# A change to a kernel

A Trainium2 kernel in raw Bass. Each change is traced through the code before it is run; then its result is given, and at the end why.

## The inputs

From the reference program:

~~~python
kernel_name = 'mk_adj_resnorm_d4_adj_r2_6266d7'
~~~

The reference program's inputs, by name, type and shape:

~~~text
x: float32 [64, 128, 256]
adj: float32 [128, 128]
L0_gnn_w3_w: float32 [256, 512]
L0_gnn_w3_b: float32 [256]
L0_gnn_u3_w: float32 [256, 256]
L0_gnn_u3_b: float32 [256]
L0_gnn_w4_w: float32 [256, 512]
L0_gnn_w4_b: float32 [256]
L0_gnn_w5_w: float32 [256, 512]
L0_gnn_w5_b: float32 [256]
L0_gnn_u5_w: float32 [256, 256]
L0_gnn_u5_b: float32 [256]
L1_gnn_Wq: float32 [256, 256]
L1_gnn_Wk: float32 [256, 256]
L1_gnn_Wv: float32 [256, 256]
L2_gnn_w_qkv: float32 [256, 768]
L2_gnn_w_proj: float32 [256, 256]
L2_gnn_b_proj: float32 [256]
L2_gnn_ln_gamma: float32 [256]
L2_gnn_ln_beta: float32 [256]
L3_gnn_W: float32 [256, 256]
L3_gnn_a: float32 [512, 1]
L3_gnn_beta: float32 [1]
~~~

## The kernel

This version passes the check below. Parts that the changes do not touch are left out, as marked.

~~~python
import concourse.bass as bass
from concourse import mybir
from contextlib import ExitStack
F32 = mybir.dt.float32
F16 = mybir.dt.float16
ALU = mybir.AluOpType
ACT = mybir.ActivationFunctionType
AX = mybir.AxisListType
B, N, D, H = 64, 128, 256, 8
P = 128
GB = 4
NG = B // GB
T = GB * N
KC = D // P
HD = D // H
HC = P // HD
ITERS = 3
EPS = 1e-5
# ... lines 19 to 22 left out
GRU_STEPS = ("spread", "keep", "reset", "gated", "fresh", "update", "candidate", "blend", "state", "nodes")
def gru_steps(more):
    out = []
    for it in range(ITERS):
        for s in GRU_STEPS:
# ... lines 28 to 37 stand in the diff
    t += [("score", 0), ("score", 1), ("score", 2), ("score", 3)]
    for b in range(GB):
# ... lines 40 to 63 stand in the diff
        self.per_group, self.step = per_group, step
        self.base = base
    def setup(self, eng):
        eng.sem_inc(self.sem, self.base)
    def at(self, g, k):
        return (g * self.per_group + k) * self.step + self.base
def build(nc, x, adj, w3_w, w3_b, u3_w, u3_b, w4_w, w4_b, w5_w, w5_b, u5_w, u5_b, Wq, Wk, Wv,
          w_qkv, w_proj, b_proj, ln_gamma, ln_beta, W3l, a3l, beta3l, out):
    ctx = ExitStack()
    with ctx:
        def sb(name, shape, dt=F32):
            return ctx.enter_context(nc.sbuf_tensor(name, shape, dt))
        def hilo(name, shape):
            return sb(name + "_hi", shape, F16), sb(name + "_lo", shape, F16)
        def sig(name, per_group, step=1, base=0):
            return Signal(ctx, nc, name, per_group, step, base)
# ... lines 80 to 82 left out
        half = sb("half", [P, 6 * GB])
        gru_bias = sb("gru_bias", [P, 3, KC])
# ... lines 85 to 89 left out
        WR, WZR, WH = hilo("WR", [P, KC, D]), hilo("WZR", [P, KC, D]), hilo("WH", [P, KC, D])
        UG, UH = hilo("UG", [P, KC, D]), hilo("UH", [P, KC, D])
        WQK, WV1 = hilo("WQK", [P, KC, D]), hilo("WV1", [P, KC, D])
        WQ2, WK2, WV2 = hilo("WQ2", [P, KC, D]), hilo("WK2", [P, KC, D]), hilo("WV2", [P, KC, D])
        WP2, WG = hilo("WP2", [P, KC, D]), hilo("WG", [P, KC, D + 2])
        x_in = sb("x_in", [P, GB, D])
        x_keep = sb("x_keep", [P, GB, D])
        hT = sb("hT", [P, KC, T])
        xT = sb("xT", [P, KC, T])
        hTs, hNs = hilo("hTs", [P, KC, T]), hilo("hNs", [P, GB, D])
# ... lines 100 to 110 stand in the diff
        u1 = sb("u1", [P, GB, D])
        junk = sb("junk", [P, N])
        norm2 = sb("norm2", [P, GB])
        q2s, k2s = hilo("q2s", [P, KC, T]), hilo("k2s", [P, KC, T])
        v2s = hilo("v2s", [P, GB, D])
        qst, kst = sb("qst", [3 * HD, H, T], F16), sb("kst", [3 * HD, H, T], F16)
        sm = sb("sm", [P, 2, HC * N])
        nmax = sb("nmax", [P, 2 * GB, HC])
        rsum = sb("rsum", [P, 2 * GB, HC])
        rinv = sb("rinv", [P, 2 * GB, HC])
# ... lines 121 to 139 stand in the diff
        def bank(name):
# ... lines 141 to 148 stand in the diff
        x_kept = sig("x_kept", 1)
        xT_ps, hT0 = sig("xT_ps", KC), sig("hT0", KC)
        hT_hi, hT_lo = sig("hT_hi", KC * ITERS), sig("hT_lo", KC * ITERS)
        hN_hi, hN_lo = sig("hN_hi", 2 * ITERS), sig("hN_lo", 2 * ITERS)
        a_ps, a_hi, a_lo = sig("a_ps", 6), sig("a_hi", 6), sig("a_lo", 6)
        r_ps, r_t, rh_f, rh_hi, rh_lo = (sig(n, 6) for n in ("r_ps", "r_t", "rh_f", "rh_hi", "rh_lo"))
# ... lines 155 to 164 stand in the diff
        q2_hi, q2_lo, k2_hi, k2_lo, v2_hi, v2_lo = (sig(n, 2) for n in
                                                    ("q2_hi", "q2_lo", "k2_hi", "k2_lo", "v2_hi", "v2_lo"))
        stacked = sig("stacked", 6 * HC, 16)
        sm_f, nmax_f, ex_f = sig("sm_f", 8), sig("nmax_f", 8), sig("ex_f", 8)
        pT_hi, pT_lo = sig("pT_hi", 8), sig("pT_lo", 8)
        rinv_f, o_f = sig("rinv_f", GB), sig("o_f", GB)
        oT_hi, oT_lo, proj_f = sig("oT_hi", 2), sig("oT_lo", 2), sig("proj_f", 2)
        base_f, baseo_f, y2_f = sig("base_f", 1), sig("baseo_f", 1), sig("y2_f", 1)
        h3_f, h3_hi, h3_lo, bh_f = sig("h3_f", GB), sig("h3_hi", 1), sig("h3_lo", 1), sig("bh_f", 1)
        presum_f, edge_f, enmax_f, eex_f, erinv_f = (sig("presum_f", 1), sig("edge_f", 2), sig("enmax_f", 1),
                                                    sig("eex_f", 1), sig("erinv_f", 1))
        a3_hi, a3_lo, g3_f, m3_f, e3_f, p3_f, y3_f = (sig("a3_hi", 1), sig("a3_lo", 1), sig("g3_f", GB, base=GB),
# ... lines 177 to 186 stand in the diff
        for b in range(GB):
            FREED["out1", b], FREED["head_out", b], FREED["h3", b] = (n2_f, b + 1), (o_f, b + 1), (h3_f, b + 1)
        for s in range(2 * GB):
# ... lines 190 to 200 stand in the diff
            eng.sem_inc(passed.sem, 1)
        stage = {}
        def staged(name, home, cols):
            stage[name] = home.rearrange("p a b -> p (a b)")[:, 0:KC * cols].rearrange("p (k d) -> p k d", k=KC)
# ... lines 205 to 212 stand in the diff
        wr_f, wzr_f, wh_f = o_n[:, 0:2, :], proj_o[:, 0:2, :], base2[:, 0:2, :]
        wa_f = sb("wa_f", [P, KC, 2])
        wa_t = ln_g[:, :, :]
# ... lines 216 to 220 left out
        WN = [(WQ2, qkv_home[:, :, 0:D], W_SCALE * HD ** -0.5), (WK2, qkv_home[:, :, D:2 * D], W_SCALE),
              (WV2, qkv_home[:, :, 2 * D:3 * D], W_SCALE), (WP2, stage["wp"], W_SCALE),
              ((WG[0][:, :, 0:D], WG[1][:, :, 0:D]), stage["wg"], W_SCALE),
              ((WG[0][:, :, D:D + 2], WG[1][:, :, D:D + 2]), wa_f, W_SCALE)]
        block = ctx.enter_context(nc.Block())
# ... lines 226 to 245 stand in the diff
            nc_dma += [(dst, src.rearrange("(k p) d -> p k d", p=P)) for dst, src in LOADS]
            nc_dma += [(qkv_home, w_qkv.rearrange("(k p) d -> p k d", p=P))]
# ... lines 248 to 253 left out
            with nc.allow_non_contiguous_dma("biases, one element per partition"):
# ... lines 255 to 257 left out
                for dst, src in nc_dma:
                    sp.dma_start(dst, src).then_inc(w_in.sem, 16)
            def load_x(g, first=False):
                if not first:
                    wait(sp, x_kept, g - 1, 1)
                    wait(sp, xT_ps, g - 1, KC)
                    wait(sp, hN_lo, g - 1, 2)
                sp.dma_start(x_in[:, :, :], x_of(g, x)).then_inc(x_loaded.sem, 16)
            def stack(g):
                for j in range(HC):
                    for dst, src, parts, lo_done in ((qst, q2s, (0, 0, 1), q2_lo), (kst, k2s, (0, 1, 0), k2_lo)):
                        if j == 0:
                            wait(sp, lo_done, g, 2)
                        for r, part in enumerate(parts):
# ... lines 272 to 289 stand in the diff
            pool.memset(ident[:, :], 0.0).then_inc(consts.sem, 1)
            pool.memset(half[:, :], -0.5).then_inc(consts.sem, 1)
# ... lines 292 to 295 left out
            def gru(step, it, g):
                k0 = KC * it
                h = xT if it == 0 else hT
                if step == "next_x":
                    for p in range(2):
                        ps = slice(2 * p, 2 * p + 2)
                        wait(pool, hN_hi, g + 1, p + 1)
                        pool.tensor_tensor(hNs[1][:, ps, :], x_in[:, ps, :], hNs[0][:, ps, :], ALU.subtract)\
                            .then_inc(hN_lo.sem, 1)
                    for c in range(KC):
                        wait(pool, hT_hi, g + 1, c + 1)
                        wait(pool, hT0, g + 1, c + 1)
                        pool.tensor_tensor(hTs[1][:, c, :], xT[:, c, :], hTs[0][:, c, :], ALU.subtract)\
                            .then_inc(hT_lo.sem, 1)
                if step == "gated":
                    for c in range(KC):
                        wait(pool, rh_hi, g, k0 + c + 1)
                        pool.tensor_tensor(rhs_[1][:, c, :], rh2[:, c, :], rhs_[0][:, c, :], ALU.subtract)\
                            .then_inc(rh_lo.sem, 1)
                if step == "candidate":
                    for c in range(KC):
                        wait(pool, c_t, g, k0 + c + 1)
                        pool.tensor_tensor(diff[:, c, :], cand[:, c, :], h[:, c, :], ALU.subtract)\
                            .then_inc(d_f.sem, 1)
                if step == "state" and it + 1 < ITERS:
                    for c in range(KC):
                        wait(pool, hT_hi, g, k0 + KC + c + 1)
                        pool.tensor_tensor(hTs[1][:, c, :], hT[:, c, :], hTs[0][:, c, :], ALU.subtract)\
# ... lines 324 to 335 stand in the diff
                                       vr[0][:, :, D:D + N], ALU.subtract).then_inc(rm_lo.sem, 1)
# ... lines 337 to 348 stand in the diff
                    wait(pool, h3_hi, g, 1)
                    pool.tensor_tensor(h3s[1][:, :, :], h3f[:, :, 0:D], h3s[0][:, :, :], ALU.subtract)\
                        .then_inc(h3_lo.sem, 1)
                    pool.tensor_scalar(bh[:, :, :], h3f[:, :, 0:D], beta_b[:, 0:1], 0.0, ALU.mult, ALU.add)\
                        .then_inc(bh_f.sem, 1)
                if step == "elu":
                    wait(pool, relu_f, g, 1)
                    pool.tensor_tensor(bh[:, :, :], bh[:, :, :], xs[2][:, :, :], ALU.add).then_inc(p3_f.sem, 1)
# ... lines 357 to 360 left out
        def _(pe):
            def mm3(dst, lhsT, rhs, first, last, again=False):
                pe.matmul(dst, lhsT[0], rhs[0], start=first, stop=False, skip_group_check=again)
                pe.matmul(dst, lhsT[0], rhs[1], start=False, stop=False, skip_group_check=again)
                return pe.matmul(dst, lhsT[1], rhs[0], start=False, stop=last, skip_group_check=again)
            def pair(t, *idx):
                return t[0][idx], t[1][idx]
            def project(dst, w, c, act, first, last, again=False):
                for k in range(KC):
                    r = mm3(dst, pair(w, slice(None), k, slice(c * P, (c + 1) * P)), pair(act, slice(None), k),
                            first and k == 0, last and k == KC - 1, again)
                return r
# ... lines 373 to 399 left out
            def gru(step, it, g):
                k0 = KC * it
# ... lines 402 to 408 stand in the diff
                        r.then_inc(xT_ps.sem, 1)
                if step == "spread":
                    if it == 0 and not (isinstance(g, int) and g == 0):
                        wait(pe, y0, g - 1, 2)
                    wait(pe, hN_lo, g, k0 + 2)
# ... lines 414 to 420 left out
                if step == "keep":
                    wait(pe, hT_lo, g, k0 + 2)
                    for c in range(KC):
                        project(SG[c][:, :], UG, c, hTs, True, False)
                if step == "reset":
                    wait(pe, a_lo, g, k0 + 2)
                    for c in range(KC):
# ... lines 428 to 434 stand in the diff
                        project(SG[c][:, :], WZR, c, aTs, False, True, again=True).then_inc(z_ps.sem, 1)
# ... lines 436 to 442 stand in the diff
                    for c in range(KC):
                        wait(pe, h_new, g, k0 + c + 1)
                        for b in range(GB):
                            r = pe.transpose(SA[b // 2][:, (b % 2) * D + c * P:(b % 2) * D + (c + 1) * P],
                                             hT[:, c, b * N:(b + 1) * N], ident[:, :])
# ... lines 448 to 459 stand in the diff
                free_bank(step, k, g)
# ... lines 461 to 467 stand in the diff
                    wait(pe, x_lo, g, 2 if step == "q1T" else 4)
                    r = project(t[:, :], dict(q1T=WQK, q2T=WQ2, k2T=WK2)[step], k, xTs, True, True)
# ... lines 470 to 508 left out
                elif step == "proj":
                    wait(pe, oT_lo, g, 2)
                    for b in range(2):
                        bb = 2 * k + b
                        for kk in range(KC):
# ... lines 514 to 522 stand in the diff
                    for b in range(GB):
                        r = pe.transpose(t[:, b * N:(b + 1) * N],
                                         h3f[:, b, D + 1:D + 2].broadcast_to([P, P]), ident[:, :])
                elif step == "attT":
                    wait(pe, eex_f, g, 1)
                    for b in range(GB):
                        r = pe.transpose(t[:, b * N:(b + 1) * N], eex[:, b * N:(b + 1) * N], ident[:, :])
                elif step == "out3":
                    wait(pe, a3_lo, g, 1)
                    wait(pe, h3_lo, g, 1)
# ... lines 533 to 539 stand in the diff
            def scaled(dst, src_, scale, done):
                act.activation(dst, src_, ACT.Copy, scale=scale).then_inc(done.sem, 1)
            for i, (dst, _, scale, cols) in enumerate(WT):
# ... lines 543 to 552 left out
            def gru(step, it, g):
                k0 = KC * it
                if step == "next_x":
                    if not (isinstance(g, int) and g == -1):
                        wait(act, a_ps, g, KC * ITERS)
# ... lines 558 to 561 left out
                    for c in range(KC):
                        wait(act, xT_ps, g + 1, c + 1)
                        act.activation(hTs[0][:, c, :], SA[c][:, :], ACT.Copy).then_inc(hT_hi.sem, 1)
                    for c in range(KC):
                        act.activation(xT[:, c, :], SA[c][:, :], ACT.Copy).then_inc(hT0.sem, 1)
# ... lines 567 to 570 left out
                if step == "spread":
                    for c in range(KC):
                        wait(act, a_ps, g, k0 + c + 1)
                        scaled(aTs[0][:, c, :], SA[c][:, :], 1 / ADJ_SCALE, a_hi)
                if step == "reset":
                    for c in range(KC):
                        wait(act, r_ps, g, k0 + c + 1)
                        act.activation(t_reset[:, c, :], SG[c][:, :], ACT.Tanh, bias=gru_bias[:, 0, c:c + 1],
                                       scale=0.5 / W_SCALE).then_inc(r_t.sem, 1)
                if step == "update":
                    for c in range(KC):
                        wait(act, z_ps, g, k0 + c + 1)
                        act.activation(t_update[:, c, :], SG[c][:, :], ACT.Tanh, bias=gru_bias[:, 1, c:c + 1],
                                       scale=0.5 / W_SCALE).then_inc(z_t.sem, 1)
# ... lines 585 to 591 stand in the diff
                        wait(act, h_new, g, k0 + c + 1)
                        act.activation(hTs[0][:, c, :], hT[:, c, :], ACT.Copy).then_inc(hT_hi.sem, 1)
                if step == "nodes" and it + 1 < ITERS:
                    for p in range(2):
                        wait(act, hN_ps, g, k0 + p + 1)
                        act.activation(hNs[0][:, 2 * p:2 * p + 2, :], SA[p][:, :].rearrange("p (b d) -> p b d", b=2),
                                       ACT.Copy).then_inc(hN_hi.sem, 1)
            def tail(step, k, g):
                if step in ("head_out", "proj", "out3"):
                    return
                if (step, k) in TILE:
                    t = tile(step, k)
# ... lines 604 to 611 stand in the diff
                    scaled(vr[0][:, pairs, 0:D], t[:, :].rearrange("p (b d) -> p b d", b=2), 1 / W_SCALE, v1_hi)
                elif step == "rel":
                    wait(act, rm_f, g, 1)
                    scaled(vr[0][:, :, D:D + N], rm[:, :].rearrange("p (b n) -> p b n", b=GB), 1.0, rm_hi)
                elif step == "out1":
                    act.activation(u1[:, k, :], t[:, 0:D], ACT.Copy).then_inc(u1_f.sem, 1)
# ... lines 618 to 623 left out
                elif step == "score":
                    wait(act, nmax_f, g, k + 1)
                    for j in range(HC):
                        r = act.activation(ex[:, k % 4, j * N:(j + 1) * N], sm[:, k % 2, j * N:(j + 1) * N], ACT.Exp,
                                           bias=nmax[:, k, j:j + 1], accum_out=rsum[:, k, j:j + 1])
# ... lines 629 to 637 left out
                elif step == "edge":
                    wait(act, h3_f, g, GB)
                    for b in range(GB):
                        r = act.activation(presum[:, b * N:(b + 1) * N], t[:, b * N:(b + 1) * N], ACT.Identity,
                                           bias=h3f[:, b, D:D + 1])
                    r.then_inc(presum_f.sem, 1)
                elif step == "edge_soft":
                    wait(act, enmax_f, g, 1)
                    for b in range(GB):
                        r = act.activation(eex[:, b * N:(b + 1) * N], edge[:, b * N:(b + 1) * N], ACT.Exp,
                                           bias=enmax[:, b:b + 1], accum_out=ersum[:, b:b + 1])
# ... lines 649 to 651 left out
                elif step == "elu":
                    wait(act, g3_f, g, GB)
                    act.activation(bh[:, :, :], g3[:, :, :], ACT.Relu).then_inc(relu_f.sem, 1)
                    wait(act, m3_f, g, 1)
                    act.activation(e3[:, :, :], m3[:, :, :], ACT.Exp).then_inc(e3_f.sem, 1)
            run_all(act, "act", gru, tail)
        @block.vector
        def _(dve):
            def low(dst, src_, scale, hi, done):
                dve.scalar_tensor_tensor(out=dst, in0=src_, scalar=scale, in1=hi, op0=ALU.mult, op1=ALU.subtract)\
                    .then_inc(done.sem, 1)
# ... lines 663 to 683 left out
                prepared(dve.tensor_tensor(wa_t[:, 2 * i:2 * i + 2, :], stage["wg"],
                                           a_bc[:, i:i + 1, :].broadcast_to([P, KC, D]), ALU.mult))
# ... lines 686 to 699 left out
            def gru(step, it, g):
                k0 = KC * it
                h = xT if it == 0 else hT
                if step == "spread":
                    for c in range(KC):
# ... lines 705 to 710 stand in the diff
                                                 op0=ALU.add, op1=ALU.mult).then_inc(rh_f.sem, 1)
                        wait(dve, rh_f, g, k0 + c + 1)
                        dve.tensor_copy(rhs_[0][:, c, :], rh2[:, c, :]).then_inc(rh_hi.sem, 1)
                if step == "blend":
# ... lines 715 to 724 stand in the diff
                        ps = slice(2 * p, 2 * p + 2)
                        t = SA[p][:, :].rearrange("p (b d) -> p b d", b=2)
                        if it + 1 < ITERS:
                            wait(dve, hN_hi, g, k0 + 2 + p + 1)
                            dve.tensor_tensor(hNs[1][:, ps, :], t, hNs[0][:, ps, :], ALU.subtract)\
                                .then_inc(hN_lo.sem, 1)
                        else:
# ... lines 732 to 760 stand in the diff
                    wait(dve, q1_hi, g, k + 1)
                    low(q1s[1][:, k, :], t[:, :], 1 / W_SCALE, q1s[0][:, k, :], q1_lo)
                elif step == "v1":
                    wait(dve, v1_hi, g, k + 1)
                    low(vr[1][:, pairs, 0:D], t[:, :].rearrange("p (b d) -> p b d", b=2), 1 / W_SCALE,
# ... lines 766 to 779 left out
                elif step == "mix1":
                    wait(dve, rn_f, g, 1)
                    for b in range(GB):
                        dve.scalar_tensor_tensor(out=y[:, b, :], in0=u1[:, b, :], scalar=rstd[:, 5, b:b + 1],
                                                 in1=xs[0][:, b, :], op0=ALU.mult, op1=ALU.add).then_inc(y1_f.sem, 1)
# ... lines 785 to 811 left out
                elif step == "head_out":
# ... lines 813 to 817 left out
                    dve.tensor_tensor(o_n[:, k, :].rearrange("p (h d) -> p h d", h=H),
                                      t[:, 0:D].rearrange("p (h d) -> p h d", h=H), ri, ALU.mult).then_inc(o_f.sem, 1)
                elif step == "oT":
# ... lines 821 to 835 stand in the diff
                elif step == "edge_soft":
                    wait(dve, presum_f, g, 1)
                    ev = edge[:, :].rearrange("p (b m) -> p b m", b=GB)
                    ab = adj_n[:, :].rearrange("p (a n) -> p a n", a=1).broadcast_to([P, GB, N])
                    dve.scalar_tensor_tensor(out=edge[:, :], in0=presum[:, :], scalar=SLOPE, in1=presum[:, :],
                                             op0=ALU.mult, op1=ALU.max).then_inc(edge_f.sem, 1)
                    wait(dve, edge_f, g, 1)
                    dve.tensor_tensor(ev, ev, ab, ALU.mult).then_inc(edge_f.sem, 1)
# ... lines 844 to 851 left out
                elif step == "out3":
# ... lines 853 to 855 left out
                    for b in range(2):
                        bb = 2 * k + b
                        dve.scalar_tensor_tensor(out=g3[:, bb, :], in0=t[:, b * D:(b + 1) * D],
                                                 scalar=erinv[:, bb:bb + 1], in1=bh[:, bb, :],
                                                 op0=ALU.mult, op1=ALU.add).then_inc(g3_f.sem, 1)
                elif step == "elu":
                    wait(dve, g3_f, g, GB)
# ... lines 863 to 869 stand in the diff
        'L0_gnn_w5_w', 'L0_gnn_w5_b', 'L0_gnn_u5_w', 'L0_gnn_u5_b', 'L1_gnn_Wq', 'L1_gnn_Wk', 'L1_gnn_Wv',
        'L2_gnn_w_qkv', 'L2_gnn_w_proj', 'L2_gnn_b_proj', 'L2_gnn_ln_gamma', 'L2_gnn_ln_beta',
        'L3_gnn_W', 'L3_gnn_a', 'L3_gnn_beta']
def kernel(**inputs):
# ... lines 874 to 879 left out
    for name in _INS:
        a = _np.ascontiguousarray(inputs[name])
        arrays[f"in_{name}"] = a
        args.append(nc.dram_tensor(f"in_{name}", a.shape, _mybir.dt.from_np(a.dtype), kind="ExternalInput").ap())
    args.append(nc.dram_tensor("out_x", (B, N, D), F32, kind="ExternalOutput").ap())
# ... lines 885 to 887 left out
~~~

## The check

Each version is built for the chip and then run in the instruction-level simulator with its race detector on. The run must end, and the outputs must be finite and agree with the reference within bounds. A version can fail by a data race, a semaphore race, a deadlock, NaN or inf, wrong values, a read of memory that it has not written, or a refusal by the build. The simulator fills memory that was never written with NaN and refuses most reads of bytes that still belong to an earlier tile.

## Change 1, to the kernel above

~~~diff
--- before.py
+++ after.py
@@ -28,10 +28,10 @@
             out.append(("gru", s, it))
             if s == "fresh" and it == 0:
                 out.append(("gru", "x_keep", it))
-            if s == "gated" and it == ITERS - 1 and more:
+            if s == "candidate" and it == ITERS - 1 and more:
                 out.append(("gru", "next_x", it))
     return out
-def tail_steps():
+def att_steps():
     t = [("ln", 0), ("ln_out", 0), ("x1T", 0), ("x1T", 1), ("q1T", 0), ("q1T", 1), ("v1", 0), ("v1", 1), ("rel", 0)]
     t += [("out1", b) for b in range(GB)] + [("mix1", 0), ("ln", 1), ("ln_out", 1)]
     t += [("x2T", 0), ("x2T", 1), ("q2T", 0), ("q2T", 1), ("k2T", 0), ("k2T", 1), ("v2", 0), ("v2", 1)]
@@ -40,24 +40,25 @@
         t += [("probT", 2 * b), ("probT", 2 * b + 1), ("head_out", b)]
         if b + 2 < GB:
             t += [("score", 2 * b + 4), ("score", 2 * b + 5)]
-    t += [("oT", 0), ("oT", 1), ("proj", 0), ("proj", 1), ("ln", 2), ("ln_out", 2), ("mix2", 0), ("ln", 3), ("ln_out", 3)]
-    t += [("x3T", 0), ("x3T", 1)] + [("h3", b) for b in range(GB)]
+    t += [("oT", 0), ("oT", 1), ("proj", 0), ("proj", 1)]
+    return [("att",) + s for s in t]
+def end_steps():
+    t = [("ln", 2), ("ln_out", 2), ("mix2", 0), ("ln", 3), ("ln_out", 3), ("x3T", 0), ("x3T", 1)]
+    t += [("h3", b) for b in range(GB)]
     t += [("edge", 0), ("edge_soft", 0), ("attT", 0), ("out3", 0), ("out3", 1), ("elu", 0), ("ln", 4), ("ln_out", 4)]
-    return [("tail",) + s for s in t]
+    return [("end",) + s for s in t]
 NO_TILE = ("ln", "ln_out", "mix1", "mix2", "edge_soft", "elu")
-PE_TILES = [s[1:] for s in tail_steps() if s[1] not in NO_TILE]
-GRU_N = len(gru_steps(True))
-MERGE = {e: [round(len(tail_steps()) * (i + 1) / GRU_N) for i in range(GRU_N)]
-         for e in ("pe", "act", "dve", "pool")}
-def body_order(engine, more=True):
-    tail, out, taken = tail_steps(), [], 0
-    full = gru_steps(True)
-    for s, n in zip(full, MERGE[engine]):
-        if more or s[1] != "next_x":
-            out.append(s)
-        out += tail[taken:n]
-        taken = max(taken, n)
-    return out + tail[taken:]
+ATT_TILES = [s[1:] for s in att_steps() if s[1] not in NO_TILE]
+END_TILES = [s[1:] for s in end_steps() if s[1] not in NO_TILE]
+def _default():
+    n = dict(g=len(gru_steps(True)), a=len(att_steps()), e=len(end_steps()))
+    return "".join(c for _, c in sorted([((i + 0.5) / n[c], c) for c in "age" for i in range(n[c])]))
+MERGE = {e: _default() for e in ("pe", "act", "dve", "pool")}
+def body_order(engine, streams):
+    steps = {"g": gru_steps(True), "a": att_steps(), "e": end_steps()}
+    out = [steps[c].pop(0) for c in MERGE[engine]]
+    assert not any(steps.values())
+    return [s for s in out if s[0] in streams]
 class Signal:
     def __init__(self, ctx, nc, name, per_group, step=1, base=0):
         self.sem = ctx.enter_context(nc.semaphore(name))
@@ -100,11 +101,12 @@
         aTs, rhs_ = hilo("aTs", [P, KC, T]), hilo("rhTs", [P, KC, T])
         t_reset, t_update = sb("t_reset", [P, KC, T]), sb("t_update", [P, KC, T])
         cand, rh2 = sb("cand", [P, KC, T]), sb("rh2", [P, KC, T])
-        diff, step_ = sb("diff", [P, KC, T]), sb("step", [P, KC, T])
+        diff = sb("diff", [P, KC, T])
         gru_out = rh2[:, :, :].rearrange("p c t -> p (c t)").rearrange("p (b d) -> p b d", b=GB)
         y = sb("y", [P, GB, D])
-        xs = [sb("x1", [P, GB, D]), sb("x2", [P, GB, D]), sb("x3", [P, GB, D]), sb("x4", [P, GB, D])]
-        xTs = hilo("xTs", [P, KC, T])
+        y_end = sb("y_end", [P, GB, D])
+        xs = [sb("x1", [P, GB, D]), sb("x2", [P, GB, D]), sb("x3", [P, GB, D]), y_end]
+        xTs, x3Ts = hilo("xTs", [P, KC, T]), hilo("x3Ts", [P, KC, T])
         q1s = hilo("q1s", [P, KC, T])
         vr = hilo("vr", [P, GB, D + N])
         rm = sb("rm", [P, T])
@@ -121,19 +123,20 @@
         ex = sb("ex", [P, 4, HC * N])
         pTs = hilo("pTs", [P, 2, H, N])
         o_n = sb("o_n", [P, GB, D])
-        oTs = hilo("oTs", [P, KC, T])
+        oTs = q1s
         proj_o = sb("proj_o", [P, GB, D])
         base2 = sb("base2", [P, GB, D])
-        ln_o = u1
+        ln_o = sb("ln_o", [P, GB, D])
         ln_g = sb("ln_g", [P, GB, D])
         h3f = sb("h3f", [P, GB, D + 2])
         h3s = hilo("h3s", [P, GB, D])
-        presum, edge = sm[:, 0, :], sm[:, 1, :]
+        flat_o = ln_o[:, :, :].rearrange("p b d -> p (b d)")
+        presum, edge = flat_o[:, 0:T], flat_o[:, T:2 * T]
         enmax, ersum, erinv = sb("enmax", [P, GB]), sb("ersum", [P, GB]), sb("erinv", [P, GB])
-        eex = ex[:, 0, :]
+        eex = ln_g[:, :, :].rearrange("p b d -> p (b d)")[:, 0:T]
         aT3 = hilo("aT3", [P, GB, N])
-        bh = o_n
-        g3, m3, e3 = proj_o, ln_g, u1
+        bh = base2
+        g3, m3, e3 = y_end, ln_g, ln_o
         stats = sb("stats", [P, 5, GB, 6])
         meanvar = sb("meanvar", [P, 5, GB, 2])
         vareps, rstd = sb("vareps", [P, 6, GB]), sb("rstd", [P, 6, GB])
@@ -141,8 +144,8 @@
             return ctx.enter_context(nc.psum_tensor(name, [P, 512], F32))
         SA = [bank(f"SA{i}") for i in range(2)]
         SG = [bank(f"SG{i}") for i in range(2)]
-        SC = [bank(f"SC{i}") for i in range(2)]
         ST = [bank(f"ST{i}") for i in range(2)]
+        SE = [bank(f"SE{i}") for i in range(2)]
         w_in, consts = sig("w_in", 0, 16), sig("consts", 0)
         prep, wps, whi, wlo = sig("prep", 0), sig("wps", 0), sig("whi", 0), sig("wlo", 0)
         x_loaded = sig("x_loaded", 1, 16)
@@ -155,10 +158,15 @@
         z_ps, z_t, c_ps, c_t = (sig(n, 6) for n in ("z_ps", "z_t", "c_ps", "c_t"))
         d_f, u_f, h_new, hN_ps = (sig(n, 6) for n in ("d_f", "u_f", "h_new", "hN_ps"))
         y0 = sig("y0", 2)
-        tile_ps = sig("tile_ps", len(PE_TILES))
-        ln_stats, ln_aggr, ln_ve, ln_rstd, ln_out = (sig("ln_stats", 20), sig("ln_aggr", 20), sig("ln_ve", 5),
-                                                     sig("ln_rstd", 5), sig("ln_out", 20))
-        x_hi, x_lo = sig("x_hi", 3 * KC), sig("x_lo", 3 * KC)
+        tile_ps, etile_ps = sig("tile_ps", len(ATT_TILES)), sig("etile_ps", len(END_TILES))
+        LN_NAMES = (("ln_stats", GB), ("ln_aggr", GB), ("ln_ve", 1), ("ln_rstd", 1), ("ln_out", GB))
+        ln_att = {n: sig("att_" + n, 2 * c) for n, c in LN_NAMES}
+        ln_end = {n: sig("end_" + n, 3 * c) for n, c in LN_NAMES}
+        def ln_sig(name, k):
+            s = (ln_att if k < 2 else ln_end)[name]
+            return s, (k if k < 2 else k - 2) * s.per_group // (2 if k < 2 else 3)
+        x_hi, x_lo = sig("x_hi", 2 * KC), sig("x_lo", 2 * KC)
+        x3_hi, x3_lo = sig("x3_hi", KC), sig("x3_lo", KC)
         q1_hi, q1_lo, v1_hi, v1_lo = (sig(n, 2) for n in ("q1_hi", "q1_lo", "v1_hi", "v1_lo"))
         rm_f, rm_hi, rm_lo = (sig(n, 1) for n in ("rm_f", "rm_hi", "rm_lo"))
         u1_f, n2_f, rn_f, y1_f = sig("u1_f", GB), sig("n2_f", GB), sig("rn_f", 1), sig("y1_f", GB)
@@ -177,10 +185,10 @@
                                                       sig("m3_f", 1), sig("e3_f", 1), sig("p3_f", 1), sig("y3_f", 1))
         relu_f, lng_f = sig("relu_f", 1), sig("lng_f", 1)
         stored = sig("stored", 1, 16, base=16)
-        TILE = {name: i for i, name in enumerate(PE_TILES)}
+        TILE = {name: i for tiles in (ATT_TILES, END_TILES) for i, name in enumerate(tiles)}
         FREED = {}
         for c in range(2):
-            FREED["x1T", c], FREED["x2T", c], FREED["x3T", c] = (x_lo, c + 1), (x_lo, c + 3), (x_lo, c + 5)
+            FREED["x1T", c], FREED["x2T", c], FREED["x3T", c] = (x_lo, c + 1), (x_lo, c + 3), (x3_lo, c + 1)
             FREED["q1T", c], FREED["v1", c] = (q1_lo, c + 1), (v1_lo, c + 1)
             FREED["q2T", c], FREED["k2T", c], FREED["v2", c] = (q2_lo, c + 1), (k2_lo, c + 1), (v2_lo, c + 1)
             FREED["oT", c], FREED["proj", c], FREED["out3", c] = (oT_lo, c + 1), (proj_f, c + 1), (g3_f, 2 * c + 2)
@@ -190,11 +198,14 @@
             FREED["score", s], FREED["probT", s] = (sm_f, s + 1), (pT_lo, s + 1)
         FREED["rel", 0], FREED["edge", 0], FREED["attT", 0] = (rm_f, 1), (presum_f, 1), (a3_lo, 1)
         def tile(name, k):
-            return ST[TILE[name, k] % 2]
+            return (ST if (name, k) in ATT_TILES else SE)[TILE[name, k] % 2]
         def tile_full(eng, g, name, k):
-            eng.wait_ge(tile_ps.sem, tile_ps.at(g, TILE[name, k] + 1))
+            s = tile_ps if (name, k) in ATT_TILES else etile_ps
+            eng.wait_ge(s.sem, s.at(g, TILE[name, k] + 1))
         def wait(eng, s, g, k):
             eng.wait_ge(s.sem, s.at(g, k))
+        def first(g):
+            return isinstance(g, int) and g == 0
         passed = sig("passed", 0)
         def gate(eng, s, g, k):
             wait(eng, s, g, k)
@@ -205,8 +216,8 @@
             return stage[name]
         LOADS = [(staged("w3", t_reset, 2 * D), w3_w), (staged("w4", t_update, 2 * D), w4_w),
                  (staged("w5", cand, 2 * D), w5_w), (staged("u3", rh2, D), u3_w), (staged("u5", diff, D), u5_w),
-                 (staged("Wq", step_, D), Wq), (staged("Wk", xs[0], D), Wk), (staged("Wv", xs[1], D), Wv),
-                 (staged("wp", xs[3], D), w_proj), (staged("wg", y, D), W3l)]
+                 (staged("Wq", y_end, D), Wq), (staged("Wk", xs[0], D), Wk), (staged("Wv", xs[1], D), Wv),
+                 (staged("wp", h3f, D), w_proj), (staged("wg", y, D), W3l)]
         qkv_home = ex[:, :, :].rearrange("p a b -> p (a b)")[:, 0:KC * 3 * D].rearrange("p (k d) -> p k d", k=KC)
         a_bc = u1[:, 0:2, :]
         bias_in = sb("bias_in", [P, 5, KC])
@@ -226,20 +237,22 @@
         def x_of(g, src):
             return src[bass.ds(g * GB, GB)].rearrange("b n d -> n b d")
         def run_all(eng, name, gru, tail):
-            def body(g, more):
-                for kind, step, k in body_order(name, more):
-                    if kind == "gru":
-                        gru(step, k, g + 1)
-                    else:
+            def body(g, streams, more=True):
+                for kind, step, k in body_order(name, streams):
+                    if kind == "gru" and (more or step != "next_x"):
+                        gru(step, k, g + 2)
+                    if kind == "att":
+                        tail(step, k, g + 1)
+                    if kind == "end":
                         tail(step, k, g)
             gru("next_x", 0, -1)
-            for _, step, it in gru_steps(True):
-                gru(step, it, 0)
-            with eng.Fori(0, NG - 2) as g:
-                body(g, True)
-            body(NG - 2, False)
-            for _, step, k in tail_steps():
-                tail(step, k, NG - 1)
+            body(-2, ("gru",))
+            body(-1, ("gru", "att"))
+            with eng.Fori(0, NG - 3) as g:
+                body(g, ("gru", "att", "end"))
+            body(NG - 3, ("gru", "att", "end"), more=False)
+            body(NG - 2, ("att", "end"))
+            body(NG - 1, ("end",))
         @block.sync
         def _(sp):
             nc_dma = [(adj_n[:, :], adj)]
@@ -272,18 +285,21 @@
                             d = dst[HD * r:HD * (r + 1), :, :].rearrange("p (c j) t -> p c j t", j=HC)[:, :, j, :]
                             sp.dma_start(d, src[part][HD * j:HD * (j + 1), :, :]).then_inc(stacked.sem, 16)
             def store(g):
-                wait(sp, ln_out, g, 20)
+                wait(sp, ln_end["ln_out"], g, 3 * GB)
                 sp.dma_start(x_of(g, out), xs[3][:, :, :]).then_inc(stored.sem, 16)
             stored.setup(sp)
             load_x(0, first=True)
             load_x(1)
-            with sp.Fori(0, NG - 2) as g:
-                load_x(g + 2)
-                stack(g)
+            load_x(2)
+            stack(0)
+            with sp.Fori(0, NG - 3) as g:
+                load_x(g + 3)
+                stack(g + 1)
                 store(g)
-            for g in (NG - 2, NG - 1):
-                stack(g)
+            for g in (NG - 3, NG - 2):
+                stack(g + 1)
                 store(g)
+            store(NG - 1)
             wait(sp, stored, NG - 1, 1)
         @block.gpsimd
         def _(pool):
@@ -324,12 +340,16 @@
                             .then_inc(hT_lo.sem, 1)
             def tail(step, k, g):
                 if step == "ln":
-                    wait(pool, ln_ve, g, k + 1)
-                    pool.tensor_tensor(rstd[:, k, :], vareps[:, k, :], half[:, 0:GB], ALU.pow).then_inc(ln_rstd.sem, 1)
-                if step == "q2T" and k == 0:
-                    wait(pool, ln_out, g, 8)
+                    s, n = ln_sig("ln_ve", k)
+                    wait(pool, s, g, n + 1)
+                    pool.tensor_tensor(rstd[:, k, :], vareps[:, k, :], half[:, 0:GB], ALU.pow)\
+                        .then_inc(ln_sig("ln_rstd", k)[0].sem, 1)
+                if step == "ln" and k == 2:
                     lb = lnbeta_b[:, :].rearrange("p (a d) -> p a d", a=1).broadcast_to([P, GB, D])
                     pool.tensor_tensor(base2[:, :, :], xs[1][:, :, :], lb, ALU.add).then_inc(base_f.sem, 1)
+                    wait(pool, proj_f, g, 2)
+                    wait(pool, base_f, g, 1)
+                    pool.tensor_tensor(base2[:, :, :], base2[:, :, :], proj_o[:, :, :], ALU.add).then_inc(baseo_f.sem, 1)
                 if step == "rel":
                     wait(pool, rm_hi, g, 1)
                     pool.tensor_tensor(vr[1][:, :, D:D + N], rm[:, :].rearrange("p (b n) -> p b n", b=GB),
@@ -337,12 +357,8 @@
                 if step == "mix1":
                     wait(pool, n2_f, g, GB)
                     pool.tensor_tensor(rstd[:, 5, :], norm2[:, :], half[:, 0:GB], ALU.pow).then_inc(rn_f.sem, 1)
-                if step == "ln" and k == 2:
-                    wait(pool, proj_f, g, 2)
-                    wait(pool, base_f, g, 1)
-                    pool.tensor_tensor(base2[:, :, :], base2[:, :, :], proj_o[:, :, :], ALU.add).then_inc(baseo_f.sem, 1)
                 if step == "ln_out" and k == 2:
-                    wait(pool, ln_out, g, 12)
+                    wait(pool, ln_end["ln_out"], g, GB)
                     gb = gamma_b[:, :].rearrange("p (a d) -> p a d", a=1).broadcast_to([P, GB, D])
                     pool.tensor_tensor(ln_g[:, :, :], ln_o[:, :, :], gb, ALU.mult).then_inc(lng_f.sem, 1)
                 if step == "edge":
@@ -402,7 +418,7 @@
                 if step == "next_x":
                     wait(pe, x_loaded, g + 1, 1)
                     if not (isinstance(g, int) and g == -1):
-                        wait(pe, a_lo, g, KC * ITERS)
+                        wait(pe, c_t, g, KC * ITERS)
                     for c in range(KC):
                         for b in range(GB):
                             r = pe.transpose(SA[c][:, b * N:(b + 1) * N], x_in[:, b, c * P:(c + 1) * P], ident[:, :])
@@ -428,7 +444,7 @@
                         project(SG[c][:, :], WR, c, aTs, False, True).then_inc(r_ps.sem, 1)
                 if step == "fresh":
                     for c in range(KC):
-                        project(SC[c][:, :], WH, c, aTs, True, False)
+                        project(SA[c][:, :], WH, c, aTs, True, False)
                 if step == "update":
                     for c in range(KC):
                         wait(pe, r_t, g, k0 + c + 1)
@@ -436,7 +452,7 @@
                 if step == "candidate":
                     wait(pe, rh_lo, g, k0 + 2)
                     for c in range(KC):
-                        project(SC[c][:, :], UH, c, rhs_, False, True).then_inc(c_ps.sem, 1)
+                        project(SA[c][:, :], UH, c, rhs_, False, True).then_inc(c_ps.sem, 1)
                 if step == "nodes":
                     if it + 1 == ITERS and not (isinstance(g, int) and g == NG - 1):
                         wait(pe, hT0, g + 1, KC)
@@ -448,12 +464,13 @@
                             if c == KC - 1 and b % 2:
                                 r.then_inc(hN_ps.sem, 1)
             def free_bank(name, k, g):
-                i = TILE[name, k]
+                tiles, i = ATT_TILES if (name, k) in ATT_TILES else END_TILES, TILE[name, k]
                 if i >= 2:
-                    s, n = FREED[PE_TILES[i - 2]]
+                    s, n = FREED[tiles[i - 2]]
                     wait(pe, s, g, n)
-                else:
-                    wait(pe, g3_f, g - 1, GB)
+                elif tiles is END_TILES or not first(g):
+                    s, n = FREED[tiles[max(j for j in range(len(tiles)) if j % 2 == i)]]
+                    wait(pe, s, g - 1, n)
             def tail(step, k, g):
                 if (step, k) not in TILE:
                     return
@@ -461,7 +478,8 @@
                 t = tile(step, k)
                 if step in ("x1T", "x2T", "x3T"):
                     layer = int(step[1]) - 1
-                    wait(pe, ln_out, g, GB * (1, 2, 4)[layer])
+                    s, n = ln_sig("ln_out", (0, 1, 3)[layer])
+                    wait(pe, s, g, n + GB)
                     for b in range(GB):
                         r = pe.transpose(t[:, b * N:(b + 1) * N], xs[layer][:, b, k * P:(k + 1) * P], ident[:, :])
                 elif step in ("q1T", "q2T", "k2T"):
@@ -514,9 +532,9 @@
                             r = mm3(t[:, b * D:(b + 1) * D], pair(oTs, slice(None), kk, slice(bb * N, (bb + 1) * N)),
                                     pair(WP2, slice(None), kk), kk == 0, kk == KC - 1)
                 elif step == "h3":
-                    wait(pe, x_lo, g, 6)
+                    wait(pe, x3_lo, g, 2)
                     for kk in range(KC):
-                        r = mm3(t[:, 0:D + 2], pair(xTs, slice(None), kk, slice(k * N, (k + 1) * N)),
+                        r = mm3(t[:, 0:D + 2], pair(x3Ts, slice(None), kk, slice(k * N, (k + 1) * N)),
                                 pair(WG, slice(None), kk), kk == 0, kk == KC - 1)
                 elif step == "edge":
                     wait(pe, h3_f, g, GB)
@@ -533,7 +551,7 @@
                     for b in range(2):
                         bb = 2 * k + b
                         r = mm3(t[:, b * D:(b + 1) * D], pair(aT3, slice(None), bb), pair(h3s, slice(None), bb), True, True)
-                r.then_inc(tile_ps.sem, 1)
+                r.then_inc((tile_ps if (step, k) in ATT_TILES else etile_ps).sem, 1)
             run_all(pe, "pe", gru, tail)
         @block.scalar
         def _(act):
@@ -585,7 +603,7 @@
                 if step == "candidate":
                     for c in range(KC):
                         wait(act, c_ps, g, k0 + c + 1)
-                        act.activation(cand[:, c, :], SC[c][:, :], ACT.Tanh, bias=gru_bias[:, 2, c:c + 1],
+                        act.activation(cand[:, c, :], SA[c][:, :], ACT.Tanh, bias=gru_bias[:, 2, c:c + 1],
                                        scale=1 / W_SCALE).then_inc(c_t.sem, 1)
                 if step == "state" and it + 1 < ITERS:
                     for c in range(KC):
@@ -604,8 +622,10 @@
                     if step not in ("rel", "score"):
                         tile_full(act, g, step, k)
                 pairs = slice(2 * k, 2 * k + 2)
-                if step in ("x1T", "x2T", "x3T"):
+                if step in ("x1T", "x2T"):
                     scaled(xTs[0][:, k, :], t[:, :], 1.0, x_hi)
+                elif step == "x3T":
+                    scaled(x3Ts[0][:, k, :], t[:, :], 1.0, x3_hi)
                 elif step == "q1T":
                     scaled(q1s[0][:, k, :], t[:, :], 1 / W_SCALE, q1_hi)
                 elif step == "v1":
@@ -705,6 +725,8 @@
                         wait(dve, a_hi, g, k0 + c + 1)
                         low(aTs[1][:, c, :], SA[c][:, :], 1 / ADJ_SCALE, aTs[0][:, c, :], a_lo)
                 if step == "gated":
+                    if it == 0 and not first(g):
+                        wait(dve, ln_att["ln_out"], g - 1, GB)
                     for c in range(KC):
                         wait(dve, r_t, g, k0 + c + 1)
                         dve.scalar_tensor_tensor(out=rh2[:, c, :], in0=t_reset[:, c, :], scalar=1.0, in1=h[:, c, :],
@@ -715,10 +737,10 @@
                     for c in range(KC):
                         wait(dve, d_f, g, k0 + c + 1)
                         wait(dve, z_t, g, k0 + c + 1)
-                        dve.scalar_tensor_tensor(out=step_[:, c, :], in0=t_update[:, c, :], scalar=1.0,
+                        dve.scalar_tensor_tensor(out=diff[:, c, :], in0=t_update[:, c, :], scalar=1.0,
                                                  in1=diff[:, c, :], op0=ALU.add, op1=ALU.mult).then_inc(u_f.sem, 1)
                         wait(dve, u_f, g, k0 + c + 1)
-                        dve.scalar_tensor_tensor(out=hT[:, c, :], in0=step_[:, c, :], scalar=0.5, in1=h[:, c, :],
+                        dve.scalar_tensor_tensor(out=hT[:, c, :], in0=diff[:, c, :], scalar=0.5, in1=h[:, c, :],
                                                  op0=ALU.mult, op1=ALU.add).then_inc(h_new.sem, 1)
                 if step == "nodes":
                     for p in range(2):
@@ -732,29 +754,36 @@
                             wait(dve, x_kept, g, 1)
                             wait(dve, hN_ps, g, k0 + p + 1)
                             dve.tensor_tensor(gru_out[:, ps, :], t, x_keep[:, ps, :], ALU.add).then_inc(y0.sem, 1)
-            norm_of = ((gru_out, xs[0]), (y, xs[1]), (proj_o, ln_o), (y, xs[2]), (y, xs[3]))
+            norm_of = ((gru_out, xs[0]), (y, xs[1]), (proj_o, ln_o), (y_end, xs[2]), (y_end, xs[3]))
             norm_in = ((y0, 2), (y1_f, GB), (proj_f, 2), (y2_f, 1), (y3_f, 1))
             def tail(step, k, g):
                 t = tile(step, k) if (step, k) in TILE else None
                 pairs = slice(2 * k, 2 * k + 2)
                 if step == "ln":
                     wait(dve, norm_in[k][0], g, norm_in[k][1])
-                    for b in range(GB):
-                        dve.bn_stats(out=stats[:, k, b, :], in_=norm_of[k][0][:, b, :]).then_inc(ln_stats.sem, 1)
-                    gate(dve, ln_stats, g, GB * k + GB)
-                    for b in range(GB):
-                        dve.bn_aggr(out=meanvar[:, k, b, :], in_=stats[:, k, b, :]).then_inc(ln_aggr.sem, 1)
-                    wait(dve, ln_aggr, g, GB * k + GB)
-                    dve.tensor_scalar(vareps[:, k, :], meanvar[:, k, :, 1], EPS, None, ALU.add).then_inc(ln_ve.sem, 1)
+                    st, n = ln_sig("ln_stats", k)
+                    for b in range(GB):
+                        dve.bn_stats(out=stats[:, k, b, :], in_=norm_of[k][0][:, b, :]).then_inc(st.sem, 1)
+                    gate(dve, st, g, n + GB)
+                    ag, n = ln_sig("ln_aggr", k)
+                    for b in range(GB):
+                        dve.bn_aggr(out=meanvar[:, k, b, :], in_=stats[:, k, b, :]).then_inc(ag.sem, 1)
+                    wait(dve, ag, g, n + GB)
+                    dve.tensor_scalar(vareps[:, k, :], meanvar[:, k, :, 1], EPS, None, ALU.add)\
+                        .then_inc(ln_sig("ln_ve", k)[0].sem, 1)
                 elif step == "ln_out":
-                    if k == 4:
-                        wait(dve, stored, g - 1, 1)
-                    wait(dve, ln_rstd, g, k + 1)
+                    if k == 1 and not first(g):
+                        wait(dve, base_f, g - 1, 1)
+                    s, n = ln_sig("ln_rstd", k)
+                    wait(dve, s, g, n + 1)
                     src_, dst = norm_of[k]
                     for b in range(GB):
                         dve.tensor_scalar(dst[:, b, :], src_[:, b, :], meanvar[:, k, b, 0:1], rstd[:, k, b:b + 1],
-                                          ALU.subtract, ALU.mult).then_inc(ln_out.sem, 1)
-                elif step in ("x1T", "x2T", "x3T"):
+                                          ALU.subtract, ALU.mult).then_inc(ln_sig("ln_out", k)[0].sem, 1)
+                elif step == "x3T":
+                    wait(dve, x3_hi, g, k + 1)
+                    low(x3Ts[1][:, k, :], t[:, :], 1.0, x3Ts[0][:, k, :], x3_lo)
+                elif step in ("x1T", "x2T"):
                     wait(dve, x_hi, g, 2 * (int(step[1]) - 1) + k + 1)
                     low(xTs[1][:, k, :], t[:, :], 1.0, xTs[0][:, k, :], x_lo)
                 elif step == "q1T":
@@ -821,15 +850,19 @@
                     wait(dve, oT_hi, g, k + 1)
                     low(oTs[1][:, k, :], t[:, :], 1.0, oTs[0][:, k, :], oT_lo)
                 elif step == "proj":
+                    if not first(g):
+                        wait(dve, baseo_f, g - 1, 1)
+                        wait(dve, ln_end["ln_out"], g - 1, GB)
                     tile_full(dve, g, step, k)
                     bb = bproj_b[:, :].rearrange("p (a d) -> p a d", a=1).broadcast_to([P, 2, D])
                     dve.scalar_tensor_tensor(out=proj_o[:, pairs, :], in0=t[:, :].rearrange("p (b d) -> p b d", b=2),
                                              scalar=1 / W_SCALE, in1=bb, op0=ALU.mult, op1=ALU.add)\
                         .then_inc(proj_f.sem, 1)
                 elif step == "mix2":
+                    wait(dve, stored, g - 1, 1)
                     wait(dve, lng_f, g, 1)
                     wait(dve, baseo_f, g, 1)
-                    dve.tensor_tensor(y[:, :, :], ln_g[:, :, :], base2[:, :, :], ALU.add).then_inc(y2_f.sem, 1)
+                    dve.tensor_tensor(y_end[:, :, :], ln_g[:, :, :], base2[:, :, :], ALU.add).then_inc(y2_f.sem, 1)
                 elif step == "edge":
                     wait(dve, h3_f, g, GB)
                     dve.tensor_copy(h3s[0][:, :, :], h3f[:, :, 0:D]).then_inc(h3_hi.sem, 1)
@@ -863,7 +896,7 @@
                     dve.tensor_scalar(m3[:, :, :], g3[:, :, :], 0.0, None, ALU.min).then_inc(m3_f.sem, 1)
                     wait(dve, p3_f, g, 1)
                     wait(dve, e3_f, g, 1)
-                    dve.scalar_tensor_tensor(out=y[:, :, :], in0=e3[:, :, :], scalar=-1.0, in1=bh[:, :, :],
+                    dve.scalar_tensor_tensor(out=y_end[:, :, :], in0=e3[:, :, :], scalar=-1.0, in1=bh[:, :, :],
                                              op0=ALU.add, op1=ALU.add).then_inc(y3_f.sem, 1)
             run_all(dve, "dve", gru, tail)
 _INS = ['x', 'adj', 'L0_gnn_w3_w', 'L0_gnn_w3_b', 'L0_gnn_u3_w', 'L0_gnn_u3_b', 'L0_gnn_w4_w', 'L0_gnn_w4_b',
~~~

### Trace

1. The hunks, in order.
- `next_x` moves from after `gated` to after `candidate` at `it == 2`. The tail splits into att and end streams, merged by `_default()`.
- `step_` goes and `diff` is updated in place. New `y_end` with `xs[3] = y_end`, new `x3Ts`, `oTs = q1s`, own `ln_o`. `presum, edge` lie in `ln_o`, `eex` in `ln_g`, `bh = base2`, `g3 = y_end`, `e3 = ln_o`.
- PSUM: `SC` goes, `SE` comes.
- Semaphores: `etile_ps`, split ln signals, `x3_hi`, `x3_lo`. `tile`, `tile_full` and `free_bank` select by stream.
- Staging: Wq in `y_end`, wp in `h3f`.
- `run_all` and sync use three stages, gru `g+2`, att `g+1`, end `g`.
- Pool does both `base2` adds at `ln 2`. The GRU candidate sum moves to `SA`. New DVE waits stand in `gated`, `ln_out 1`, `proj`, `mix2`.

2. Space. Removed per partition: `step_` 4096, x4 4096, `oTs` 4096. Added: `y_end` 4096, `x3Ts` 2×2048, `ln_o` 4096. Net 0. PSUM has SA, SG, ST, SE, 2 each, so 8 banks of 2 KiB, the 8 that the Trainium skill gives under PSUM. The eight added semaphores are few.

3. Merge counts: gru 30+2 = 32, att 9+7+8+4+16+4 = 48, end 7+4+8 = 19. All engines use one string. Sort keys are (i+0.5)/n. `s[0] in streams` matches "gru", "att", "end". A wait on something later in that string could then deadlock.
- `gated` it 0 (3.5/32 = .109) waits `ln_att["ln_out"]`, g-1, 4; DVE's own `ln_out 0` is at 1.5/48 = .031, earlier.
- `ln_out 1` (.323) waits `base_f` of the end group; pool's `ln 2` is at .026.
- `proj` (.97) waits `baseo_f` at .026 and end `ln_out 2` at .079.
- `mix2` (.13) waits `stored` g-1, issued in the previous sync trip.

4. Trips. NG = 16. Body(-2) runs gru 0. Body(-1) runs gru 1, att 0. Fori covers 0..12: gru 2..14, att 1..13, end 0..12. Body(13) runs gru 15 without `next_x`, att 14, end 13; body(14) att 15, end 14; body(15) end 15. Sync: loads 0, 1, 2 then 3..15; stacks 0, then 1..13, 14, 15; stores 0..12, 13, 14, 15. Does sync block a need? `load_x(G+3)` waits `x_kept` of G+2, produced at .17 of body G, before `q2T` of att G+1 (.38), so `stack(G+1)` comes in time. `next_x` for G+3 needs only that load. No cycle.

5. SA with the candidate sum. `fresh` writes `SA[c]` with start True; PE has waited `a_lo` k0+2 in `reset`, and each `a_lo` waits `a_hi`, so both readers are done. `candidate` adds with start False. Could another SA write fall between? `next_x` is now after `candidate` and waits `c_t`, g, 6. The Trainium skill says in its PSUM page that a `first_mm` clears the whole bank's bits; none is issued in SA between the two. `nodes` of it 2 waits `hT0` g+1, 2, after ACT's last SA read. For it 0 and 1 `nodes` waits `h_new`, which follows `d_f` and `c_t`. The next group's `spread` waits `y0` g-1, 2.

6. Overwrites by the later `next_x`. `hTs` and `hNs` are overwritten only after PE's `xT_ps` and `a_ps`, g, 6. PE is now past `keep` and `update`; matmuls complete in program order by the skill's TensorE page. `xT` has readers only at it 0 and in Pool's `next_x`. Four lines of ACT's `next_x` are left out; the printed ones suffice for hTs and xT.

7. `diff` in place: the second DVE op waits `u_f`. Pool's next overwrite waits `c_t`, downstream of PE's wait on `h_new`. `gru_out` aliases `rh2`; the new `gated` wait at(0,4) = 4 for g = 1 covers `ln_out 0`. It is skipped for g = 0, where no group precedes.

8. ATT tiles: 2+2+2+1+4+8+4+16+4 = 43, an odd count. Does x1T of the next group wait for the right tile? i=0 takes j=42, `proj 1`, ST[0], `proj_f` 2; i=1 takes j=41, `proj 0`, ST[1], `proj_f` 1. Right. END has 10: i=0 gives j=8, `g3_f` 2; i=1 gives j=9, `g3_f` 4. At g = 0 these are at(-1,2) = -4+2+4 = 2 and 4, both met by the base 4.

9. Ln indices: `ln_sig("ln_out", 1)` gives 8//2 = 4, with GB 8, the total. End k=3: 12//3 = 4; k=4: 8. The store waits 12. x3T asks layer index 3, so end 8. `ln_ve` offsets are 0,1 and 0,1,2.

10. Removed wait `ln_out, g, 8` before pool's `xs[1]` read: pool now waits end `ln_ve`, which follows DVE's `proj_f` wait; `proj_f` follows PE tiles after x2T, which waited `ln_out` 8. Closed. The opposite direction is `base_f` g-1. `proj_o` is reused only after `baseo_f` and end `ln_out` 4, both readers.

11. `base2` as `bh`: pool writes `bh` after `h3_hi`; DVE's `mix2` read is confirmed by `y2_f` before `ln 3`. The next group's `base2` write waits end `ln_ve`, after DVE's `ln 4` waited `y3_f` of the old group, the last `bh` read. ACT's relu write waits `g3_f` 4.

12. `ln_o` and `ln_g`: ACT writes `presum` after `h3_f`, DVE having waited `lng_f` in `mix2`. `eex` follows `enmax_f`, after `y2_f`. `m3` follows out3, whose tile lies behind PE's attT transposes. `e3` follows `m3_f`; DVE waits `e3_f` before anything reuses either. Slices 0:512 and 512:1024 fit 4×256.

13. `y_end`: `mix2` waits `stored` at 16g+16, which is the base 16 at g=0, so the previous store has read it. `g3` lands there after `ln_out 3`; its final overwrite waits `p3_f` (after `relu_f`) and `e3_f`. `ln_out 4` runs in place over identical patterns, each element reading its own place. Legal for VectorE.

14. `oTs = q1s`: ACT writes at oT after `tile_full`, behind PE's rel. The next q1T tile follows PE's proj reads and the `oT_lo` wait. `x3Ts` is rewritten behind x3T tiles, after the old h3 matmuls. Staging in `y_end` and `h3f` (512 of 1032 columns) is consumed before `mix2` and h3, since the compute engines wait for `wlo` of all the prepared weights before `run_all`.

15. Names: `SC`, `PE_TILES`, `ln_out` and `step_` have no printed use left; the left-out lines cannot be checked. `first` as a parameter of `mm3`, `project` and `load_x` shadows the function only there.

16. No fault is found. The riskiest new access is the `fresh` sum held open in SA, closed by `wait(pe, a_lo, g, k0 + 2)` before it and by `wait(pe, c_t, g, KC * ITERS)` in the moved `next_x`. The forecast is a pass, with residual doubt on unprinted lines.

Verdict before the run: it passes the check (chance of passing: 84 in 100).

### Result

The version failed with a data race.

~~~text
PsumBankConflict: PSUM bank conflict (core 0): PE WRITE(SA1) and the earlier Activation READ(SA1) both use PSUM bank 1, partitions 0-31, and nothing orders them: the earlier instruction is Activation instruction #29 and engine PE is only synchronized with Activation instructions through #28.
Prior Instruction I-4002 : ACT Activation wait:S[c_ps]>=2 out=[dt.float32@cand_set+512:[[1024, 128], [1, 512]]] in=[dt.float32@SA1_set:[[512, 128], [1, 512]], dt.float32@gru_bias_set+5:[[6, 128], [1, 1]], 0.0625, 0] func=ActivationFunctionType.Tanh  update:S[c_t]++1
Current Instruction I-731 :  PE Matmult out=[dt.float32@SA1_set:[[512, 128], [1, 128]]] in=[dt.float32@ident_set:[[128, 128], [1, 128]], dt.float32@hT_set+256:[[1024, 128], [1, 128]]] start_tensor_calc=True stop_tensor_calc=True is_transpose=True tile_size=(128, 128) tile_position=(0, 0) 
~~~

## Trying a fix

The current instruction is PE's transpose into SA1 from `hT_set+256`: `nodes`, c = 0, b = 2. The prior one is ACT's `candidate` Tanh of SA1, c = 1, since it waits for `c_ps` 2 in iteration 0 of group 0. In `nodes` the first pass waits only for `h_new` k0+1, which follows `c_t` k0+1, yet its four transposes write both SA banks. ACT is thus known through #28, not #29. Step 5 overlooked this difference of c. Moving the candidate sum from `SC` to `SA` set it off. PE must have both Tanh reads before its first transpose; `c_t` k0+KC before the loop supplies that and leaves the `h_new` waits per c. The other printed SA writers, `fresh`, `candidate`, `spread` and `next_x`, wait for both halves or write only after `c_t` 6.

~~~diff
--- before.py
+++ after.py
@@ -455,4 +455,5 @@
                         project(SA[c][:, :], UH, c, rhs_, False, True).then_inc(c_ps.sem, 1)
                 if step == "nodes":
+                    wait(pe, c_t, g, k0 + KC)
                     if it + 1 == ITERS and not (isinstance(g, int) and g == NG - 1):
                         wait(pe, hT0, g + 1, KC)
~~~

`c_t` counts 6 per group, so k0+2 is reached exactly when ACT has read both banks in that iteration. ACT's two Tanh operations need only `c_ps`, which PE posts in `candidate`, before `nodes`, so no deadlock arises. No space or semaphore is added. The first fault showed early, in group 0, so a later clash in the three merged stages or in left-out lines may still be hidden; the recounted reuses look closed. Chance of passing: 80 in 100.

The patched version passed the check.

The run confirms that the added wait closes the reported race and that no second fault shows; the patched version was not run on a chip. It cures the fault. "before its first transpose" asks too much: b = 0 and 1 write only SA0, so `c_t` k0+KC is needed first at b = 2, inside the loop. Their overlap with SA1's Tanh is given up. "waits only for `h_new`" fails at it 2, where `hT0` is mostly waited for too.

## Why change 1 failed

The deciding rule is the Trainium skill's PSUM page's and the message's: accesses of two engines to one bank and quadrant must be ordered. Before the change the Tanh read `SC[c]`, which `nodes` never writes. On a chip an overlap would raise `PSUM_COLLISION` and could corrupt the read. Pool and DVE work before `h_new` probably makes it rare, but nothing excludes it (not run).

The trace in hindsight. Step 5 went wrong: "For it 0 and 1 `nodes` waits `h_new`, which follows `d_f` and `c_t`." The waits were named without their counts. Writing them beside the bank indices of the first trip would have shown the gap.

The same step says `nodes` of it 2 waits `hT0`. The printed condition skips that wait for g = NG - 1; the added line of the patched version stands outside that condition.

Step 5 relied on `wait(pe, c_t, g, KC * ITERS)` for `next_x`, which covers both readers; `nodes` had no such line. Step 16 then took the open sum as the riskiest access and closed only its start and the moved `next_x`.

To carry over. When an accumulator moves into banks that a later step rewrites, list each reader's count per bank and the banks written in the first trip of the later loop. A per-chunk wait does not by itself cover later chunks, so it is too little where that trip also writes a bank whose readers it does not cover.
